# A change to a kernel

A Trainium2 kernel in raw Bass. Each change is traced through the code before it is run; then its result is given, and at the end why.

## The inputs

From the reference program:

~~~python
kernel_name = 'mk_macaron_d2_jaxref_r4_c1d1af'
~~~

The reference program's inputs, by name, type and shape:

~~~text
L0_attn_x: float32 [8, 1024, 256]
L0_attn_Wqkv_w: float32 [768, 256]
L0_attn_Wqkv_b: float32 [768]
L0_attn_out_w: float32 [256, 256]
L0_attn_out_b: float32 [256]
L0_attn_gamma_raw: float32 [16]
L0_ffn_w_gate: float32 [704, 256]
L0_ffn_w_up: float32 [704, 256]
L0_ffn_w_down: float32 [256, 704]
L1_attn_w_q: float32 [256, 256]
L1_attn_w_k: float32 [256, 256]
L1_attn_w_v: float32 [256, 256]
L1_attn_w_o: float32 [256, 256]
L1_attn_gate: float32 [16]
L1_attn_memories: float32 [4, 16, 16, 16]
L1_attn_memory_norms: float32 [4, 16, 16]
L1_ffn_W1: float32 [1024, 256]
L1_ffn_b1: float32 [1024]
L1_ffn_W2: float32 [256, 1024]
L1_ffn_b2: float32 [256]
~~~

## The kernel

This version passes the check below. Parts that the changes do not touch are left out, as marked.

~~~python
from contextlib import ExitStack
import concourse.bass as bass
from concourse import mybir
P = 128
D = 256
NT = 64
NS = 16
NF = 704
NG = 2 * NF
FF = 1024
EPS_LN = 1e-5
EPS_A = 1e-6
# ... lines 13 to 16 left out
R32 = mybir.dt.float32r
ALU = mybir.AluOpType
ACT = mybir.ActivationFunctionType
AX = mybir.AxisListType.X
def macaron(nc, x, wgu, wd, wqkv, bqkv, bv, wo0, bo0, gam, w1, b1, w2, b2, aw, awo, gate, mem, mnorm, cst, out):
    pwd = nc.dram_tensor("pw_scratch", [16, 256], F32, kind="Internal").ap()
    top = ExitStack()
    with top:
        def sb(stack, name, shape, dt=F32):
            return stack.enter_context(nc.sbuf_tensor(name, shape, dt))
        def sem(name):
            return top.enter_context(nc.semaphore("s_" + name))
        PSA = top.enter_context(nc.psum_tensor("ps", [P, 4096], F32))
        PS = [PSA[:, 512 * i:512 * i + 512] for i in range(8)]
# ... lines 31 to 39 left out
        X = sb(top, "X", [P, NT, D])
        ident = sb(top, "ident", [P, P])
        tri = sb(top, "tri", [P, P])
        par = sb(top, "par", [P, 2])
        ones = sb(top, "ones", [P, P])
# ... lines 45 to 49 left out
        rs = [sb(top, f"rs{i}", [P, 4]) for i in range(2)]
        nb = [sb(top, f"nb{i}", [P, 4]) for i in range(2)]
        XN = sb(top, "XN", [P, 4, D])
        XTH = [sb(top, f"XTH{i}", [P, 2, 512], R32) for i in range(2)]
        XTL = [sb(top, f"XTL{i}", [P, 2, 512], R32) for i in range(2)]
        xf = XN[:, :, :].rearrange("p j d -> p (j d)")
        lay0 = ExitStack()
# ... lines 57 to 67 stand in the diff
        HX = [sb(f0, f"fHX{i}", [P, NF]) for i in range(2)]
        sc = [sb(f0, f"fsc{i}", [P, 44]) for i in range(3)]
        sn = sb(f0, "fsn", [P, 44])
        rc = [sb(f0, f"frc{i}", [P, 44]) for i in range(2)]
        HT = [sb(f0, f"fHT{i}", [P, 6, P]) for i in range(2)]
        WN = sb(f0, "WN", [P, 11, D])
# ... lines 74 to 79 stand in the diff
        bq = sb(a0, "a0bq", [P, 4])
        bm = sb(a0, "a0bm", [P, 4])
        bvt = sb(a0, "a0bv", [P, D])
        bot = sb(a0, "a0bo", [P, D])
        pw = sb(a0, "a0pw", [16, 256])
        rev = sb(a0, "a0rev", [P, P])
        g1 = sb(a0, "a0g1", [16, 4])
        DT = sb(a0, "a0DT", [P, 2, 4, 64])
        KD = sb(a0, "a0KD", [P, 16])
# ... lines 89 to 100 stand in the diff
        a0tmp = [sb(a0, f"a0tmp{i}", [P, 2, 32]) for i in range(2)]
        a0S = [sb(a0, f"a0S{i}", [P, 2, 32]) for i in range(4)]
# ... lines 103 to 149 stand in the diff
        d_x = [sem(f"d_x{i}") for i in range(NS)]
        s_set = sem("set")
        s_bn, s_ag, s_ve, s_rs, s_nb = sem("bn"), sem("ag"), sem("ve"), sem("rs"), sem("nb")
        s_xn, s_xb, s_xt, s_xh, s_xl = sem("xn"), sem("xb"), sem("xt"), sem("xh"), sem("xl")
        s_xd = sem("xd")
        chunk = lambda F: (F // 16, F % 16)
        def stats(dve, S, i, k):
            F = 16 * S + i
            b = F % 2
            if k < 4:
                if S == 0 and k == 0:
                    dve.wait_ge(d_x[i], 16)
                elif k == 0:
                    dve.wait_ge(s_xd, 64 * (S - 1) + 4 * i + 4)
                t = dve.bn_stats(st[b][:, k, :], X[:, 4 * i + k, :])
                if k == 3:
                    t.then_inc(s_bn, 1)
            else:
                if k == 4:
                    dve.wait_ge(s_bn, F + 1)
                t = dve.bn_aggr(mv[b][:, k - 4, :], st[b][:, k - 4, :])
                if k == 7:
                    t.then_inc(s_ag, 1)
        def spread(pool, S, i):
            F = 16 * S + i
            b = F % 2
            pool.wait_ge(s_ag, F + 1)
            pool.tensor_scalar(ve[b][:, :], mv[b][:, :, 1], EPS_LN, None, ALU.add).then_inc(s_ve, 1)
            pool.wait_ge(s_ve, F + 1)
            pool.tensor_tensor(rs[b][:, :], ve[b][:, :], nhalf[:, :], ALU.pow).then_inc(s_rs, 1)
            pool.wait_ge(s_rs, F + 1)
            pool.tensor_tensor(nb[b][:, :], mv[b][:, :, 0], rs[b][:, :], ALU.mult).then_inc(s_nb, 1)
            pool.wait_ge(s_nb, 2 * F + 1)
            pool.tensor_scalar(nb[b][:, :], nb[b][:, :], -1.0, None, ALU.mult).then_inc(s_nb, 1)
        def norm(act, S, i):
            F = 16 * S + i
            b = F % 2
            act.wait_ge(s_nb, 2 * F + 2)
            if S in (0, 2) and i:
                act.wait_ge(s_qxv, 8 * S + i)
            elif F:
                act.wait_ge(s_xt, 2 * F)
            for j in range(4):
                t = act.activation(XN[:, j, :], X[:, 4 * i + j, :], ACT.Identity,
                                   scale=rs[b][:, j:j + 1], bias=nb[b][:, j:j + 1])
            t.then_inc(s_xn, 1)
# ... lines 196 to 200 left out
        def turn_pe(pe, F, k, bank, src):
            for j in range(4):
                t = pe.transpose(bank[:, 128 * j:128 * j + 128], src[:, D * j + 128 * k:D * j + 128 * k + 128],
                                 ident[:, :])
            t.then_inc(s_xt, 1)
# ... lines 206 to 238 left out
        s_qxam, s_qxsn, s_qxrc, s_qxv = sem("qxam"), sem("qxsn"), sem("qxrc"), sem("qxv")
        s_qxa, s_qxt, s_qxq, s_qxx = sem("qxa"), sem("qxt"), sem("qxq"), sem("qxx")
        s_gu = sem("gu")
        def x_scale(dve, S, i):
            b, g = i % 2, 8 * S + i
            dve.wait_ge(s_xn, 16 * S + i + 1)
            if i:
                dve.wait_ge(s_xl, 2 * (16 * S + i))
            dve.tensor_reduce(xam, s3(xf), AX, ALU.max, apply_absolute_value=True).then_inc(s_qxam, 1)
            dve.wait_ge(s_qxam, g + 1)
            dve.tensor_scalar(xsn[:, :], xam, 1.0 / 6.0 / NUDGE, 1e-12 / NUDGE, ALU.mult, ALU.max).then_inc(s_qxsn, 1)
            dve.tensor_scalar(xsc[b][:, :], xam, 1.0 / 6.0, 1e-12, ALU.mult, ALU.max)
            dve.wait_ge(s_qxsn, g + 1)
            dve.reciprocal(xrc[:, :], xsn[:, :]).then_inc(s_qxrc, 1)
        def x_value(pool, S, i):
            g = 8 * S + i
            pool.wait_ge(s_qxrc, g + 1)
            if i:
                pool.wait_ge(s_xt, 2 * (16 * S + i))
            pool.tensor_tensor(s3(XV[:, :]), s3(xf), cast16(xrc[:, :], 64), ALU.mult).then_inc(s_qxv, 1)
# ... lines 259 to 264 left out
        def x_grid(dve, S, i, h):
            g = 8 * S + i
            v = XV[:, 512 * h:512 * h + 512]
            dve.wait_ge(s_qxa, 2 * g + h + 1)
            step_up(dve, v, xmag).then_inc(s_qxt, 1)
            dve.wait_ge(s_qxt, 2 * g + h + 1)
            step_down(dve, v, xmag).then_inc(s_qxq, 1)
        def x_scaled(pool, S, i):
            g = 8 * S + i
            pool.wait_ge(s_qxq, 2 * g + 2)
# ... lines 275 to 284 stand in the diff
            turn_act(act, 16 * S + i, k, PS[3])
        def x_low(dve, S, i, k):
            low_dve(dve, 16 * S + i, k, PS[3])
# ... lines 288 to 318 left out
        s_wt, s_wh, s_wl, s_wdt = sem("wt"), sem("wh"), sem("wl"), sem("wdt")
# ... lines 320 to 347 left out
            def low(m):
                k, c0, n = wcol[m]
                sl = slice(128 * c0, 128 * (c0 + n))
                dve.wait_ge(s_wh, m + 1)
                dve.tensor_tensor(WGL[:, k, sl], wbank[m][:, 0:128 * n], WGH[:, k, sl].bitcast(F32),
                                  ALU.subtract).then_inc(s_wl, 1)
# ... lines 354 to 472 left out
        s_sg, s_hm, s_ham, s_hsn, s_hrc = sem("sg"), sem("hm"), sem("ham"), sem("hsn"), sem("hrc")
        s_hv, s_ha, s_hq1, s_hq2, s_hx = sem("hv"), sem("ha"), sem("hq1"), sem("hq2"), sem("hx")
        s_ht, s_he, s_dn = sem("ht"), sem("he"), sem("dn")
# ... lines 476 to 478 left out
        def ffn0_pe(pe, S):
# ... lines 480 to 492 left out
            for n in range(NT + 4):
                t = tb + n
                i, j = n // 4, n % 4
                if 4 <= n < NT + 4:
                    q = t - 4
                    pe.wait_ge(s_he, q + 1)
                    for c in range(6):
# ... lines 500 to 506 stand in the diff
                        pe.wait_ge(s_xl, 2 * (16 * S + i) + 2)
                    up(n, 0)
                if 3 <= n < NT + 3:
                    q = t - 3
                    pe.wait_ge(s_hx, q + 1)
                    if n > 3:
                        pe.wait_ge(s_xd, 64 * S + n - 3)
# ... lines 514 to 521 left out
        def ffn0_act(act, S):
            tb = 32 * S
# ... lines 524 to 530 stand in the diff
                    act.wait_ge(s_hv, q + 1)
                    if n > 1:
                        act.wait_ge(s_hq2, q)
                    act.activation(mag.bitcast(R32), V[(n - 1) % 2][:, :], ACT.Abs, scale=MAGIC).then_inc(s_ha, 1)
# ... lines 535 to 541 left out
                if n < NT:
                    act.wait_ge(s_gu, 3 * t + 2)
                    if n > 1:
                        act.wait_ge(s_hm, t - 1)
# ... lines 546 to 548 left out
                if n < NT and i + 2 < NS:
                    if j == 2:
# ... lines 551 to 556 stand in the diff
                t = tb + n
                u = n % 2
# ... lines 559 to 564 left out
                if 4 <= n < NT + 4:
                    dve.wait_ge(s_dn, t - 3)
                    dve.scalar_tensor_tensor(out=X[:, n - 4, :], in0=down, scalar=0.5,
                                             in1=X[:, n - 4, :], op0=ALU.mult, op1=ALU.add).then_inc(s_xd, 1)
# ... lines 569 to 585 stand in the diff
                    if n > 1:
                        dve.wait_ge(s_hv, t - 1)
                    dve.tensor_tensor(H[u][:, :], PSA[:, NF:NG], SG[u][:, :], ALU.mult).then_inc(s_hm, 1)
                    dve.wait_ge(s_hm, t + 1)
                    if n:
                        dve.wait_ge(s_ha, t)
                    dve.tensor_reduce(am, s3(H[u][:, :]), AX, ALU.max, apply_absolute_value=True).then_inc(s_ham, 1)
# ... lines 593 to 600 left out
        def ffn0_pool(pool, S):
            tb = 32 * S
            for n in range(NT + 2):
# ... lines 604 to 611 left out
                if 2 <= n < NT + 2:
                    q = t - 2
                    pool.wait_ge(s_hq2, q + 1)
                    if n > 3:
                        pool.wait_ge(s_ht, q - 1)
                    pool.tensor_tensor(s3(HX[n % 2][:, :]), s3(V[n % 2][:, :]), cast16(sc[(n - 2) % 3][:, :], 44),
# ... lines 618 to 634 stand in the diff
        s_pj, s_pa, s_qp, s_vp, s_vr, s_vt = sem("pj"), sem("pa"), sem("qp"), sem("vp"), sem("vr"), sem("vt")
        s_kx, s_kp, s_sc, s_am, s_it = sem("kx"), sem("kp"), sem("sc"), sem("am"), sem("it")
        s_av, s_up, s_ss, s_ye, s_op = sem("av"), sem("up"), sem("ss"), sem("ye"), sem("op")
# ... lines 638 to 640 left out
        stated = lambda j: 29 * (j // 16) + min(2 * (j % 16) + 1, 29)
# ... lines 642 to 648 stand in the diff
                    if n % 8 < 7:
                        yield ("u", n)
                if n >= 2:
                    yield ("o", n - 2)
# ... lines 653 to 659 left out
        def emptied0(kind, n, q=0):
# ... lines 661 to 664 left out
            return {"v": (s_vr, n + 1), "s": (s_am, 4 * n + q + 1),
# ... lines 666 to 681 stand in the diff
            for m in range(2):
                rows = slice(64 * m, 64 * m + 64)
                hank = bass.AP(tensor=pwd.tensor, offset=256 * m + 64, ap=[[1, 64], [512, 8], [1, 64]])
                sp.dma_start(hankel[rows, 0:512].rearrange("p (a t) -> p a t", a=8), hank).then_inc(d_hank, 16)
                last = bass.AP(tensor=pwd.tensor, offset=127, ap=[[1, 64], [256, 16], [1, 4]])
                sp.dma_start(hankel[rows, 512:576].rearrange("p (a t) -> p a t", a=16), last).then_inc(d_hank, 16)
# ... lines 688 to 751 stand in the diff
            for n in range(NT):
# ... lines 753 to 759 left out
        def attn0_pe(pe):
# ... lines 761 to 765 left out
            def turn_x(i):
                for k in range(2):
                    bank = take("t", i, k)
                    if k == 0:
                        pe.wait_ge(s_xn, 16 + i + 1)
                    turn_pe(pe, 16 + i, k, bank, xf)
            def proj(i, os):
                F = 16 + i
# ... lines 774 to 824 left out
            def grow(n):
# ... lines 826 to 830 left out
                for k in range(2):
                    for q in range(4):
                        for h in range(2 if n % 8 < 7 else 1):
                            rows, gs = slice(64 * h, 64 * h + 64), slice(32 * q, 32 * q + 32)
                            c = 128 * k + 32 * q
                            t = pe.matmul(banks[h][gs, 32 * k:32 * k + 32], a0KP[n % 2][rows, c:c + 32],
                                          Vt[n % 3][rows, 4 * k + q:256:8], start=True, stop=True,
# ... lines 838 to 844 stand in the diff
                m = n - 1
                i, j = n // 4, n % 4
                if n < NT:
                    F = 16 + i
                    ts = slice(128 * j, 128 * j + 128)
# ... lines 850 to 857 left out
                    for k in range(2):
                        t = pe.transpose(bank[:, 256 + 128 * k:384 + 128 * k], KT[i % 2][:, k, ts], ident[:, :])
# ... lines 860 to 865 stand in the diff
                if n < NT:
# ... lines 867 to 881 left out
        def attn0_act(act):
            def turn_x(i):
                if i > 1:
                    act.wait_ge(s_vp, 4 * (i - 2) + 4)
                for k in range(2):
                    turn_act(act, 16 + i, k, bank0("t", i, k))
            def proj(i, os):
# ... lines 889 to 892 left out
                for o in os:
                    bank = bank0("p", i, o)
                    act.wait_ge(s_pj, 4 * i + o + 1)
                    if o < 2:
                        act.activation(QT[w][:, o, :], bank[:, :], ACT.Identity,
                                       bias=bq[:, o:o + 1]).then_inc(s_pa, 1)
                    else:
                        act.activation(KT[w][:, o - 2, :], bank[:, :], ACT.Identity, scale=0.25, bias=bq[:, o:o + 1])
                        for m in range(2):
                            t = act.activation(KM[w][:, o - 2, :].rearrange("p (b m t) -> p b m t", b=8, m=2)[:, :, m, :],
# ... lines 903 to 913 stand in the diff
                if n < NT:
# ... lines 915 to 917 left out
                    act.activation(VK[n % 2][:, :], bank0("v", n)[:, :], ACT.Copy).then_inc(s_vr, 1)
# ... lines 919 to 932 left out
        def attn0_dve(dve):
            def low(i):
                for k in range(2):
                    low_dve(dve, 16 + i, k, bank0("t", i, k))
# ... lines 937 to 957 left out
            def state(j):
# ... lines 959 to 967 left out
                if j % 16:
                    dve.wait_ge(s_ss, masked(j))
                    for k in range(2):
                        t = dve.scalar_tensor_tensor(
                            out=a0S[u][:, k, :], in0=a0S[(j - 1) % 4][:, k, :], scalar=GQ[:, k, 63:64],
# ... lines 973 to 983 stand in the diff
                    decay(n)
# ... lines 985 to 987 left out
                if n >= 2:
# ... lines 989 to 992 left out
                    dve.tensor_tensor(X[:, p, :], bank0("o", p)[:, 0:256], X[:, p, :], ALU.add).then_inc(s_xd, 1)
                if n < NT and j == 2 and i + 2 < NS:
                    for k in range(8):
                        stats(dve, 1, i + 2, k)
                if n < NT and i + 1 < NS:
                    if j == 0:
                        low(i + 1)
                    if j == 1:
# ... lines 1001 to 1007 stand in the diff
            for n in range(NT):
# ... lines 1009 to 1013 left out
                pool.tensor_tensor(Vt[n % 3][:, :], VK[n % 2][:, 0:256], bvt[:, :], ALU.add).then_inc(s_vt, 1)
# ... lines 1015 to 1024 left out
        def attn0_end(e):
            e.wait_ge(s_op, NT)
            e.wait_ge(s_ye, NT)
            e.wait_ge(s_xd, 64 + NT)
            e.wait_ge(s_xb, NS)
        d_aw, d_a1 = sem("d_aw"), sem("d_a1")
        s_a1v, s_a1h, s_a1l, s_mb, s_g1 = sem("a1v"), sem("a1h"), sem("a1l"), sem("mb"), sem("g1")
        s_v1z, s_on = sem("v1z"), sem("on")
        d_b1, d_w = sem("d_b1"), [sem("d_w1"), sem("d_w2")]
        s_tern, s_ternp = sem("tern"), sem("ternp")
        s_u1, s_ge, s_hh, s_hl, s_d1 = sem("u1"), sem("ge"), sem("hh"), sem("hl"), sem("d1")
# ... lines 1036 to 1078 stand in the diff
        off = gt[:, 3, :].rearrange("p (a b) -> p b a", b=2)
        off = bass.AP(tensor=off.tensor, offset=off.offset, ap=[list(off.ap[0]), [1, 2], [0, 16], [2, 8]])
# ... lines 1081 to 1086 stand in the diff
            sp.dma_start(a1WO[:, :, :], awo.rearrange("(k p) n -> p k n", p=P)).then_inc(d_aw, 16)
        def attn1_set_act(act, n):
            k, cs = part1(n)
# ... lines 1090 to 1093 left out
            act.activation(a1WH[:, k, cs], a1WS[:, k, cs], ACT.Copy).then_inc(s_a1h, 1)
        def attn1_set_dve(dve, n):
# ... lines 1096 to 1127 left out
            if n > 3:
                k, cs = part1(n - 4)
                dve.wait_ge(s_a1h, n - 3)
                dve.tensor_tensor(a1WL[:, k, cs], a1WS[:, k, cs], a1WH[:, k, cs].bitcast(F32),
# ... lines 1132 to 1137 stand in the diff
            pool.memset(ON[:, :, :], 0.0).then_inc(s_v1z, 1)
            pool.wait_ge(s_v1z, 1)
            for k in range(2):
                for b in range(2):
                    rows = slice(64 * b, 64 * b + 64)
# ... lines 1143 to 1148 left out
        def ffn1_pe(pe, S):
            tb = 64 * (S - 3)
            def turn_x(i):
                F = 16 * S + i
                pe.wait_ge(s_xn, F + 1)
                for k in range(2):
                    if i:
# ... lines 1156 to 1164 stand in the diff
                if S == 5 and m == 4:
                    pe.wait_ge(n_yte, NT)
                    pe.wait_ge(s_xd, 64 * 5)
                if m < 8 * NS:
                    F = 16 * S + i
# ... lines 1170 to 1196 left out
        def ffn1_act(act, S):
            tb = 64 * (S - 3)
            def turn_x(i):
                if i > 1:
                    act.wait_ge(s_u1, tb + 8 * (i - 2) + 8)
# ... lines 1202 to 1209 stand in the diff
                i, f = m // 8, m % 8
                u, w = m % 4, m % 8
# ... lines 1212 to 1214 left out
                act.activation(Hf[u][:, :], PS[m % 2][:, :], ACT.Gelu, bias=B1[:, f:f + 1]).then_inc(s_ge, 1)
# ... lines 1216 to 1225 left out
        def ffn1_dve(dve, S):
            tb = 64 * (S - 3)
            def low(i):
                if i > 1:
# ... lines 1230 to 1239 stand in the diff
                    dve.wait_ge(s_hh, tb + m + 1)
                    dve.tensor_tensor(Hl[m % 8][:, :], Hf[m % 4][:, :], Hh[m % 8][:, :].bitcast(F32),
                                      ALU.subtract).then_inc(s_hl, 1)
                    if f == 0 and (i + 1 < NS or S == 3):
                        for k in range(8):
                            stats(dve, *chunk(16 * S + i + 1), k)
# ... lines 1246 to 1253 left out
                if q >= 0 and q % 8 == 7:
# ... lines 1255 to 1258 left out
                    for j in range(4):
                        o = PS[4 + 2 * v + j // 2][:, 256 * (j % 2):256 * (j % 2) + 256]
                        n = 4 * i + j
                        dve.scalar_tensor_tensor(out=X[:, n, :], in0=o, scalar=0.5, in1=X[:, n, :], op0=ALU.mult,
# ... lines 1263 to 1269 stand in the diff
                spread(pool, 4, 0)
                spread(pool, 4, 1)
        def store_sp(sp):
            for i in range(NS):
                sp.wait_ge(s_xd, 64 * 5 + 4 * i + 4)
# ... lines 1275 to 1325 left out
        def attn1_pe(pe):
# ... lines 1327 to 1332 left out
            def turn_x(i):
                bank = take("t", i)
                pe.wait_ge(s_xn, 64 + i + 1)
                for k in range(2):
                    turn_pe(pe, 64 + i, k, bank[:, 512 * k:512 * k + 512], xf)
            def proj(i, g):
                F = 64 + i
# ... lines 1340 to 1348 left out
            def values_keys(n):
                i, j = n // 4, n % 4
                F = 64 + i
# ... lines 1352 to 1498 left out
            def turn_x(i):
                if i > 1:
                    act.wait_ge(n_vk, 4 * (i - 2) + 4)
                for k in range(2):
                    turn_act(act, 64 + i, k, half1(k, "t", i))
# ... lines 1504 to 1573 left out
            def low(i):
                for k in range(2):
                    low_dve(dve, 64 + i, k, half1(k, "t", i))
# ... lines 1577 to 1714 left out
            attn1_sp(sp)
            store_sp(sp)
# ... lines 1717 to 1730 stand in the diff
            attn1_act(act)
            ffn1_act(act, 5)
        @block.gpsimd
# ... lines 1734 to 1741 stand in the diff
            ffn0_pool(pool, 2)
# ... lines 1743 to 1746 left out
        @block.vector
# ... lines 1748 to 1760 stand in the diff
            attn1_dve(dve)
            ffn1_dve(dve, 5)
        @block.tensor
# ... lines 1764 to 1776 stand in the diff
            attn1_pe(pe)
            ffn1_pe(pe, 5)
def kernel(L0_attn_x, L0_attn_Wqkv_w, L0_attn_Wqkv_b, L0_attn_out_w, L0_attn_out_b, L0_attn_gamma_raw,
# ... lines 1780 to 1790 left out
    wqkv = a(L0_attn_Wqkv_w).T
    wqkv = np.concatenate([wqkv[:, 0:512], wqkv[:, 512:768][:, eo]], axis=1)
# ... lines 1793 to 1826 left out
~~~

## The check

Each version is built for the chip and then run in the instruction-level simulator with its race detector on. The run must end, and the outputs must be finite and agree with the reference within bounds. A version can fail by a data race, a semaphore race, a deadlock, NaN or inf, wrong values, a read of memory that it has not written, or a refusal by the build. The simulator fills memory that was never written with NaN and refuses most reads of bytes that still belong to an earlier tile.

## Change 1, to the kernel above

~~~diff
--- before.py
+++ after.py
@@ -57,11 +57,11 @@
         WGH = sb(lay0, "WGH", [P, 2, NG], R32)
         WGL = sb(lay0, "WGL", [P, 2, NG], R32)
         WDT = sb(lay0, "WDT", [P, 6, D])
+        XV = sb(lay0, "fXV", [P, 4 * D])
+        xsc = [sb(lay0, f"fxsc{i}", [P, 64]) for i in range(2)]
+        xsn = sb(lay0, "fxsn", [P, 64])
+        xrc = sb(lay0, "fxrc", [P, 64])
         f0 = ExitStack()
-        XV = sb(f0, "fXV", [P, 4 * D])
-        xsc = [sb(f0, f"fxsc{i}", [P, 64]) for i in range(2)]
-        xsn = sb(f0, "fxsn", [P, 64])
-        xrc = sb(f0, "fxrc", [P, 64])
         SG = [sb(f0, f"fSG{i}", [P, NF]) for i in range(2)]
         H = [sb(f0, f"fH{i}", [P, NF]) for i in range(2)]
         V = [sb(f0, f"fV{i}", [P, NF]) for i in range(2)]
@@ -74,6 +74,16 @@
         WDN = sb(f0, "WDN", [P, 2, NF])
         f0.close()
         a0 = ExitStack()
+        QTb = sb(a0, "a0qt1", [P, 2, 512])
+        KMb = sb(a0, "a0km1", [P, 2, 1024])
+        KTb = sb(a0, "a0kt1", [P, 2, 512])
+        QPb = sb(a0, "a0qp1", [P, 2, 512])
+        a0A = [sb(a0, f"a0A{i}", [P, 1024]) for i in range(2)]
+        VK = [sb(a0, f"a0vk{i}", [P, 512]) for i in range(2)]
+        QT = [sb(a0, "a0qt0", [P, 2, 512]), QTb]
+        KM = [sb(a0, "a0km0", [P, 2, 1024]), KMb]
+        KT = [sb(a0, "a0kt0", [P, 2, 512]), KTb]
+        QP = [sb(a0, "a0qp0", [P, 2, 512]), QPb]
         a0WH = sb(a0, "a0wh", [P, 2, 768], R32)
         a0WL = sb(a0, "a0wl", [P, 2, 768], R32)
         a0WO = sb(a0, "a0wo", [P, 2, D])
@@ -89,12 +99,6 @@
         GQ = sb(a0, "a0GQ", [P, 2, 64])
         bdp = sb(a0, "a0bdp", [P, 32])
         par25 = sb(a0, "a0par", [P, 2])
-        QT = [sb(a0, f"a0qt{i}", [P, 2, 512]) for i in range(2)]
-        KM = [sb(a0, f"a0km{i}", [P, 2, 1024]) for i in range(2)]
-        KT = [sb(a0, f"a0kt{i}", [P, 2, 512]) for i in range(2)]
-        QP = [sb(a0, f"a0qp{i}", [P, 2, 512]) for i in range(2)]
-        a0A = [sb(a0, f"a0A{i}", [P, 1024]) for i in range(2)]
-        VK = [sb(a0, f"a0vk{i}", [P, 512]) for i in range(2)]
         Vt = [sb(a0, f"a0vt{i}", [P, D]) for i in range(3)]
         VP = [sb(a0, f"a0vp{i}", [P, 2, D]) for i in range(2)]
         a0KP = [sb(a0, f"a0kp{i}", [P, D]) for i in range(2)]
@@ -103,47 +107,53 @@
         a0YT = [sb(a0, f"a0YT{i}", [P, D]) for i in range(2)]
         a0.close()
         lay0.close()
-        lay1 = top.enter_context(ExitStack())
-        W1T = sb(lay1, "W1T", [P, 2, FF], R32)
-        W2T = sb(lay1, "W2T", [P, 8, D], R32)
-        B1 = sb(lay1, "B1", [P, 8])
-        B2 = sb(lay1, "B2", [P, D])
         f1 = ExitStack()
-        tws = [sb(f1, f"tws{i}", [P, 2048]) for i in range(2)]
-        tam = [sb(f1, f"tam{i}", [P, 64]) for i in range(2)]
-        ta1 = [sb(f1, f"ta1{i}", [P, 4]) for i in range(2)]
-        ta = [sb(f1, f"ta{i}", [P, 2048]) for i in range(2)]
         Hh = [sb(f1, f"gHh{i}", [P, 512], R32) for i in range(8)]
         Hl = [sb(f1, f"gHl{i}", [P, 512], R32) for i in range(8)]
         Hf = [sb(f1, f"gHf{i}", [P, 512]) for i in range(4)]
         f1.close()
         a1 = ExitStack()
-        a1WH = sb(a1, "a1wh", [P, 2, 768], R32)
-        a1WL = sb(a1, "a1wl", [P, 2, 768], R32)
-        a1WO = sb(a1, "a1wo", [P, 2, D])
-        MBC = sb(a1, "a1mb", [P, 2, 128])
-        TR = sb(a1, "a1tr", [P, 64])
-        ON = sb(a1, "a1on", [P, 2, 32])
-        S0 = sb(a1, "a1s0", [P, 2, 64])
-        a1S = [sb(a1, f"a1S{i}", [P, 2, 64]) for i in range(4)]
-        VP1 = [sb(a1, f"a1vp{i}", [P, 2, 288]) for i in range(2)]
-        PRY = sb(a1, "a1pry", [P, 1536])
-        RC = sb(a1, "a1rc", [P, 10, 80])
-        CF = [sb(a1, f"a1cf{i}", [P, 64]) for i in range(2)]
-        RM = [sb(a1, f"a1rm{i}", [P, 64]) for i in range(2)]
         SQ = [sb(a1, f"a1sq{i}", [P, 2, 512]) for i in range(4)]
         SK = sb(a1, "a1sk", [P, 2, 512])
         KM1 = [sb(a1, f"a1km{i}", [P, 2, 1024]) for i in range(2)]
         a1A = sb(a1, "a1A", [P, 1024])
         VK1 = [sb(a1, f"a1vk{i}", [P, 768]) for i in range(2)]
         NU = [sb(a1, f"a1nu{i}", [P, 384]) for i in range(2)]
-        L = sb(a1, "a1l", [P, 10, 384])
-        sx = [sb(a1, f"a1sx{i}", [P, 16]) for i in range(3)]
         PR2 = sb(a1, "a1P2", [P, 1024])
         a1YT = [sb(a1, f"a1YT{i}", [P, D]) for i in range(2)]
+        VP1 = [sb(a1, f"a1vp{i}", [P, 2, 288]) for i in range(2)]
+        CF = [sb(a1, f"a1cf{i}", [P, 64]) for i in range(2)]
+        RM = [sb(a1, f"a1rm{i}", [P, 64]) for i in range(2)]
+        sx = [sb(a1, f"a1sx{i}", [P, 16]) for i in range(3)]
+        a1.close()
+        lay1 = top.enter_context(ExitStack())
+        sb(lay1, "over", [P, 15880])
+        W1T = sb(lay1, "W1T", [P, 2, FF], R32)
+        W2T = sb(lay1, "W2T", [P, 8, D], R32)
+        B1 = sb(lay1, "B1", [P, 8])
+        B2 = sb(lay1, "B2", [P, D])
+        t1 = ExitStack()
+        tws = [sb(t1, f"tws{i}", [P, 2048]) for i in range(2)]
+        tam = [sb(t1, f"tam{i}", [P, 64]) for i in range(2)]
+        tsum = sb(t1, "tsum", [P, 2])
+        ta1 = [sb(t1, f"ta1{i}", [P, 4]) for i in range(2)]
+        ta = [sb(t1, f"ta{i}", [P, 512]) for i in range(2)]
+        t1.close()
+        a1w = ExitStack()
+        a1WH = sb(a1w, "a1wh", [P, 2, 768], R32)
+        a1WL = sb(a1w, "a1wl", [P, 2, 768], R32)
+        a1WO = sb(a1w, "a1wo", [P, 2, D])
+        MBC = sb(a1w, "a1mb", [P, 2, 128])
+        TR = sb(a1w, "a1tr", [P, 64])
+        ON = sb(a1w, "a1on", [P, 2, 32])
+        S0 = sb(a1w, "a1s0", [P, 2, 64])
+        a1S = [sb(a1w, f"a1S{i}", [P, 2, 64]) for i in range(4)]
+        PRY = sb(a1w, "a1pry", [P, 1536])
+        RC = sb(a1w, "a1rc", [P, 10, 80])
+        L = sb(a1w, "a1l", [P, 10, 384])
         PR = [PRY[:, 0:1024], PR2[:, :]]
         Y = [PRY[:, 1024:1280], PRY[:, 1280:1536]]
-        a1.close()
+        a1w.close()
         d_id, d_tri, d_par, d_g = sem("d_id"), sem("d_tri"), sem("d_par"), sem("d_g")
         s_g1a = sem("g1a")
         d_wgu, d_wd = [sem(f"d_wgu{i}") for i in range(4)], sem("d_wd")
@@ -275,10 +285,13 @@
             pool.tensor_tensor(s3(XV[:, :]), s3(XV[:, :]), cast16(xsc[i % 2][:, :], 64), ALU.mult).then_inc(s_qxx, 1)
         def x_turn_pe(pe, S, i, k):
             F = 16 * S + i
-            pe.wait_ge(s_qxx, 8 * S + i + 1)
+            if i < NS:
+                pe.wait_ge(s_qxx, 8 * S + i + 1)
+            else:
+                pe.wait_ge(s_xn, F + 1)
             if F or k:
                 pe.wait_ge(s_xl, 2 * F + k)
-            turn_pe(pe, F, k, PS[3], XV)
+            turn_pe(pe, F, k, PS[3], XV if i < NS else xf)
         def x_turn_act(act, S, i, k):
             if i > 1:
                 act.wait_ge(s_gu, 3 * (32 * S + 4 * (i - 2) + 3) + 3)
@@ -500,7 +513,16 @@
                         m = 128 if c < 5 else 64
                         h = pe.matmul(down, HT[n % 2][0:m, c, :], WDT[0:m, c, :], start=(c == 0), stop=(c == 5))
                     h.then_inc(s_dn, 1)
-                if n < NT and j in (2, 3) and i + 1 < NS:
+                if n == 34 and S == 0:
+                    pe.wait_ge(s_qxx, i + 2)
+                    attn0_set_pe(pe, 0)
+                if n == 38 and S == 0:
+                    pe.wait_ge(s_qxx, i + 2)
+                    attn0_set_pe(pe, 1)
+                if n == 22 and S == 2:
+                    pe.wait_ge(s_qxx, 16 + i + 2)
+                    ffn1_set_pe(pe)
+                if n < NT and j in (2, 3):
                     x_turn_pe(pe, S, i + 1, j - 2)
                 if n < NT:
                     if j == 0:
@@ -524,7 +546,9 @@
             for n in range(NT + 3):
                 t = tb + n
                 i, j = n // 4, n % 4
-                if n < NT and j in (2, 3) and i + 1 < NS:
+                if n in (34, 38) and S == 0:
+                    attn0_set_act(act, 2 + (n - 34) // 4)
+                if n < NT and j in (2, 3):
                     x_turn_act(act, S, i + 1, j - 2)
                 if 1 <= n < NT + 1:
                     q = t - 1
@@ -551,6 +575,10 @@
                         norm(act, S, i + 2)
                     if j == 3:
                         x_mag(act, S, i + 2, 0)
+                if n == NT - 4:
+                    norm(act, S + 1, 0)
+                if n in (8, 9) and S == 0:
+                    attn0_set_act(act, n - 8)
         def ffn0_dve(dve, S):
             tb = 32 * S
             for n in range(NT + 5):
@@ -569,17 +597,19 @@
                 if 2 <= n < NT + 2:
                     dve.wait_ge(s_hq1, q + 1)
                     step_down(dve, v, mag).then_inc(s_hq2, 1)
-                if n < NT and i + 1 < NS:
-                    if j < 2:
-                        x_grid(dve, S, i + 1, j)
-                    else:
-                        x_low(dve, S, i + 1, j - 2)
-                if n < NT and i + 2 < NS:
-                    if j < 3:
-                        for k in ((0, 1), (2, 3), (4, 5, 6, 7))[j]:
-                            stats(dve, S, i + 2, k)
-                    else:
-                        x_scale(dve, S, i + 2)
+                if n in when0 and S == 0:
+                    attn0_set_dve(dve, when0.index(n))
+                if n in when1 and S == 2:
+                    ffn1_set_dve(dve, when1.index(n))
+                if n < NT and j < 2 and i + 1 < NS:
+                    x_grid(dve, S, i + 1, j)
+                if n < NT and j > 1:
+                    x_low(dve, S, i + 1, j - 2)
+                if n < NT and j < 3 and i + 2 <= NS:
+                    for k in ((0, 1), (2, 3), (4, 5, 6, 7))[j]:
+                        stats(dve, *chunk(16 * S + i + 2), k)
+                if n < NT and j == 3 and i + 2 < NS:
+                    x_scale(dve, S, i + 2)
                 if n < NT:
                     dve.wait_ge(s_sg, t + 1)
                     dve.wait_ge(s_gu, 3 * t + 3)
@@ -618,17 +648,14 @@
                                        ALU.mult).then_inc(s_hx, 1)
                 if n < NT and j == 1 and i + 1 < NS:
                     x_scaled(pool, S, i + 1)
-                if n < NT and i + 2 < NS:
-                    if j == 2:
-                        spread(pool, S, i + 2)
-                    if j == 3:
-                        x_value(pool, S, i + 2)
-        def ffn0_end(e, S):
-            e.wait_ge(s_dn, 32 * S + NT)
-            e.wait_ge(s_he, 32 * S + NT)
-            e.wait_ge(s_hx, 32 * S + NT)
-            e.wait_ge(s_xd, 64 * S + NT)
-        d_wqkv, d_a0, d_pw, d_hank = sem("d_wqkv"), sem("d_a0"), sem("d_pw"), sem("d_hank")
+                if n < NT and j == 2 and i + 2 <= NS:
+                    spread(pool, *chunk(16 * S + i + 2))
+                if n < NT and j == 3 and i + 2 < NS:
+                    x_value(pool, S, i + 2)
+        def ffn0_banks(pe, S):
+            pe.wait_ge(s_hm, 32 * S + NT)
+            pe.wait_ge(s_hq2, 32 * S + NT)
+        d_wqkv, d_a0, d_pw, d_hank, d_gam = sem("d_wqkv"), sem("d_a0"), sem("d_pw"), sem("d_hank"), sem("d_gam")
         s_a0h, s_a0l, s_bm, s_ga, s_gb, s_dt, s_dte = (sem("a0h"), sem("a0l"), sem("bm"), sem("ga"), sem("gb"),
                                                       sem("dt"), sem("dte"))
         s_pz, d_vp = sem("pz"), [sem("d_vp0"), sem("d_vp1")]
@@ -642,7 +669,7 @@
         def numbered(names):
             return {name: i for i, name in enumerate(names)}
         def slots0():
-            yield from [("t", 0, 0), ("t", 0, 1), *[("p", 0, o) for o in range(4)]]
+            yield from [("p", 0, o) for o in range(4)]
             for n in range(NT + 2):
                 if n < NT:
                     yield from [("v", n), *[("s", n, q) for q in range(4)]]
@@ -666,16 +693,15 @@
                     "u": (s_ss, masked(2 * n + 1)), "o": (s_xd, 64 + n + 1)}[kind]
         hankel = QP[0][:, :, :].rearrange("p k t -> p (k t)")
         def attn0_set_sp(sp):
-            ffn0_end(sp, 0)
-            for k in range(2):
-                sp.dma_start(KM[k][:, :, :].rearrange("p k t -> p (k t)")[:, 0:768],
-                             wqkv[128 * k:128 * k + 128, :]).then_inc(d_wqkv, 16)
+            sp.dma_start(g1[:, 0:1], gam).then_inc(d_gam, 16)
             sp.dma_start(rev[:, :], cst[1]).then_inc(d_a0, 16)
             sp.dma_start(a0WO[:, :, :], wo0.rearrange("(k p) n -> p k n", p=P)).then_inc(d_a0, 16)
             sp.dma_start(bq[:, :], bqkv).then_inc(d_a0, 16)
             sp.dma_start(bvt[:, :], bv.broadcast_to([P, D])).then_inc(d_a0, 16)
             sp.dma_start(bot[:, :], bo0.broadcast_to([P, D])).then_inc(d_a0, 16)
-            sp.dma_start(g1[:, 0:1], gam).then_inc(d_a0, 16)
+            sp.wait_ge(s_wt, 12)
+            for k in range(2):
+                sp.dma_start(KM[0][:, k, 0:768], wqkv[128 * k:128 * k + 128, :]).then_inc(d_wqkv, 16)
             sp.wait_ge(s_gb, 12)
             sp.dma_start(pwd[:, :], pw[:, :]).then_inc(d_pw, 16)
             sp.wait_ge(d_pw, 16)
@@ -688,64 +714,73 @@
             for k in range(2):
                 rep = bass.AP(tensor=pwd.tensor, offset=8 * k * 256 + 128, ap=[[256, 8], [0, 16], [1, 64]])
                 sp.dma_start(GQ[:, k, :], rep).then_inc(d_hank, 16)
-        def attn0_set_act(act):
-            ffn0_end(act, 0)
-            act.wait_ge(d_wqkv, 32)
-            for k in range(2):
-                act.activation(a0WH[:, k, :], KM[k][:, :, :].rearrange("p k t -> p (k t)")[:, 0:768],
-                               ACT.Copy).then_inc(s_a0h, 1)
-            act.wait_ge(d_a0, 96)
+        def attn0_set_exp(act):
+            act.wait_ge(d_gam, 16)
             act.activation(g1[:, 1:2], g1[:, 0:1], ACT.Exp, scale=-1.0).then_inc(s_ga, 1)
             act.wait_ge(d_g, 16)
             act.activation(gt[:, 1, :], gt[:, 0, :], ACT.Exp, scale=-1.0).then_inc(s_g1a, 1)
-            act.wait_ge(s_dt, 2)
-            act.activation(DT[:, :, :, :].rearrange("p k q t -> p (k q t)"), PS[0][:, :], ACT.Copy)
-            act.activation(KD[:, :], PS[1][:, 0:64].rearrange("p (h t) -> p h t", h=16)[:, :, 0], ACT.Copy).then_inc(s_dte, 1)
-        def attn0_set_dve(dve):
-            ffn0_end(dve, 0)
-            for k in range(2):
-                dve.wait_ge(s_a0h, k + 1)
-                dve.tensor_tensor(a0WL[:, k, :], KM[k][:, :, :].rearrange("p k t -> p (k t)")[:, 0:768],
-                                  a0WH[:, k, :].bitcast(F32), ALU.subtract).then_inc(s_a0l, 1)
-            dve.wait_ge(d_a0, 96)
-            dve.wait_ge(d_par, 16)
-            dve.tensor_scalar(bq[:, 2:4], bq[:, 2:4], 0.25, None, ALU.mult).then_inc(s_bm, 1)
-            dve.wait_ge(s_bm, 1)
-            dve.tensor_tensor(bm[:, 0:2], bq[:, 2:4], par[:, 0:1].broadcast_to([P, 2]), ALU.mult)
-            dve.tensor_tensor(bm[:, 2:4], bq[:, 2:4], par[:, 1:2].broadcast_to([P, 2]), ALU.mult)
-            dve.tensor_scalar(par25[:, :], par[:, :], 0.25, None, ALU.mult).then_inc(s_bm, 1)
-            dve.tensor_copy(bdp[:, 0:16], par[:, 0:1].broadcast_to([P, 16]))
-            dve.tensor_copy(bdp[:, 16:32], par[:, 1:2].broadcast_to([P, 16])).then_inc(s_bm, 1)
-            dve.wait_ge(s_ga, 1)
-            dve.tensor_scalar(g1[:, 2:3], g1[:, 1:2], 1.0, None, ALU.add).then_inc(s_gb, 1)
-            dve.wait_ge(s_gb, 1)
-            dve.reciprocal(g1[:, 3:4], g1[:, 2:3]).then_inc(s_gb, 1)
-            dve.wait_ge(s_gb, 2)
-            dve.memset(pw[:, 0:127], 0.0).then_inc(s_gb, 1)
-            dve.memset(pw[:, 127:128], 1.0).then_inc(s_gb, 1)
-            dve.tensor_copy(pw[:, 128:129], g1[:, 3:4]).then_inc(s_gb, 1)
-            for j in range(7):
-                n = 2 ** j
-                dve.wait_ge(s_gb, 5 + j)
-                dve.tensor_scalar(pw[:, 128 + n:128 + 2 * n], pw[:, 128:128 + n], pw[:, 127 + n:128 + n], None,
-                                  ALU.mult).then_inc(s_gb, 1)
-        def attn0_set_pe(pe):
-            ffn0_end(pe, 0)
+        def attn0_set_act(act, n):
+            if n < 2:
+                act.wait_ge(d_wqkv, 32)
+                act.activation(a0WH[:, n, :], KM[0][:, n, 0:768], ACT.Copy).then_inc(s_a0h, 1)
+            if n == 2:
+                act.wait_ge(s_dt, 1)
+                act.activation(DT[:, :, :, :].rearrange("p k q t -> p (k q t)"), PS[3][:, :], ACT.Copy).then_inc(s_dte, 1)
+            if n == 3:
+                act.wait_ge(s_dt, 2)
+                act.activation(KD[:, :], PS[3][:, 0:64].rearrange("p (h t) -> p h t", h=16)[:, :, 0],
+                               ACT.Copy).then_inc(s_dte, 1)
+        when0 = (10, 11, 12, 13, 14, 15, 16, 17)
+        def attn0_set_dve(dve, n):
+            if n < 2:
+                dve.wait_ge(s_a0h, n + 1)
+                dve.tensor_tensor(a0WL[:, n, :], KM[0][:, n, 0:768], a0WH[:, n, :].bitcast(F32),
+                                  ALU.subtract).then_inc(s_a0l, 1)
+            if n == 2:
+                dve.wait_ge(d_a0, 80)
+                dve.wait_ge(d_par, 16)
+                dve.tensor_scalar(bq[:, 2:4], bq[:, 2:4], 0.25, None, ALU.mult).then_inc(s_bm, 1)
+                dve.wait_ge(s_bm, 1)
+                dve.tensor_tensor(bm[:, 0:2], bq[:, 2:4], par[:, 0:1].broadcast_to([P, 2]), ALU.mult)
+                dve.tensor_tensor(bm[:, 2:4], bq[:, 2:4], par[:, 1:2].broadcast_to([P, 2]), ALU.mult).then_inc(s_bm, 1)
+            if n == 3:
+                dve.tensor_scalar(par25[:, :], par[:, :], 0.25, None, ALU.mult)
+                dve.tensor_copy(bdp[:, 0:16], par[:, 0:1].broadcast_to([P, 16]))
+                dve.tensor_copy(bdp[:, 16:32], par[:, 1:2].broadcast_to([P, 16])).then_inc(s_bm, 1)
+            if n == 4:
+                dve.wait_ge(s_ga, 1)
+                dve.tensor_scalar(g1[:, 2:3], g1[:, 1:2], 1.0, None, ALU.add).then_inc(s_gb, 1)
+                dve.wait_ge(s_gb, 1)
+                dve.reciprocal(g1[:, 3:4], g1[:, 2:3]).then_inc(s_gb, 1)
+            if n == 5:
+                dve.wait_ge(s_gb, 2)
+                dve.memset(pw[:, 0:127], 0.0).then_inc(s_gb, 1)
+                dve.memset(pw[:, 127:128], 1.0).then_inc(s_gb, 1)
+                dve.tensor_copy(pw[:, 128:129], g1[:, 3:4]).then_inc(s_gb, 1)
+            if n > 5:
+                for j in range(0, 4) if n == 6 else range(4, 7):
+                    a = 2 ** j
+                    dve.wait_ge(s_gb, 5 + j)
+                    dve.tensor_scalar(pw[:, 128 + a:128 + 2 * a], pw[:, 128:128 + a], pw[:, 127 + a:128 + a], None,
+                                      ALU.mult).then_inc(s_gb, 1)
+        def attn0_set_pe(pe, n):
             pe.wait_ge(d_hank, 96)
-            pe.wait_ge(d_a0, 96)
-            pe.matmul(PS[0][:, :], rev[:, :], hankel[:, 0:512], start=True, stop=True).then_inc(s_dt, 1)
-            pe.matmul(PS[1][:, 0:64], rev[:, :], hankel[:, 512:576], start=True, stop=True).then_inc(s_dt, 1)
+            pe.wait_ge(d_a0, 80)
+            src = hankel[:, 0:512] if n == 0 else hankel[:, 512:576]
+            pe.matmul(PS[3][:, 0:512 if n == 0 else 64], rev[:, :], src, start=True, stop=True).then_inc(s_dt, 1)
+            pe.wait_ge(s_dte, n + 1)
         def attn0_set_pool(pool):
-            ffn0_end(pool, 0)
+            pool.wait_ge(s_qxv, 2)
             for v in VP:
                 pool.memset(v[64:128, :, 0:128], 0.0)
                 t = pool.memset(v[0:64, :, 128:256], 0.0)
             t.then_inc(s_pz, 1)
+            pool.wait_ge(s_pz, 1)
         def attn0_ready(e):
             e.wait_ge(s_a0l, 2)
             e.wait_ge(s_bm, 3)
             e.wait_ge(d_hank, 96)
-            e.wait_ge(s_dte, 1)
+            e.wait_ge(s_dte, 2)
             e.wait_ge(s_pz, 1)
         def attn0_sp(sp):
             attn0_ready(sp)
@@ -838,7 +873,7 @@
                                           skip_group_check=True)
                             if k == 1 and q == 3:
                                 t.then_inc(s_up, 1)
-            turn_x(0)
+            ffn0_banks(pe, 0)
             proj(0, (0, 1))
             proj(0, (2, 3))
             for n in range(NT + 2):
@@ -860,6 +895,8 @@
                     t.then_inc(s_kx, 1)
                 if n < NT:
                     scores(n)
+                if n == 0:
+                    pe.wait_ge(s_xd, NT)
                 if 0 <= m < NT:
                     enter(m)
                     values(m)
@@ -903,11 +940,10 @@
                                                bank[:, :].rearrange("p (b t) -> p b t", b=8), ACT.Identity,
                                                scale=par25[:, m:m + 1], bias=bm[:, 2 * m + o - 2:2 * m + o - 1])
                         t.then_inc(s_pa, 1)
-            norm(act, 1, 0)
-            turn_x(0)
             proj(0, (0, 1))
             proj(0, (2, 3))
             norm(act, 1, 1)
+            act.wait_ge(s_dn, NT)
             for n in range(NT + 1):
                 m = n - 1
                 i, j = n // 4, n % 4
@@ -973,11 +1009,8 @@
                             in1=a0tmp[j % 2][:, k, :], op0=ALU.mult, op1=ALU.add)
                     t.then_inc(s_ss, 1)
             for k in range(8):
-                stats(dve, 1, 0, k)
-            low(0)
+                stats(dve, 1, 1, k)
             late(0)
-            for k in range(8):
-                stats(dve, 1, 1, k)
             for n in range(NT + 2):
                 i, j = n // 4, n % 4
                 if n < NT:
@@ -1001,7 +1034,6 @@
                         late(i + 1)
         def attn0_pool(pool):
             attn0_ready(pool)
-            spread(pool, 1, 0)
             add_bias(pool, 1, 0, bot[:, :], 0)
             spread(pool, 1, 1)
             add_bias(pool, 1, 1, bot[:, :], 0)
@@ -1036,43 +1068,57 @@
         d_out = sem("d_out")
         LAG = 5
         def ffn1_set_sp(sp):
-            ffn0_end(sp, 2)
+            attn0_end(sp)
             sp.dma_start(B1[:, :], b1).then_inc(d_b1, 16)
             sp.dma_start(B2[:, :], b2.broadcast_to([P, D])).then_inc(d_b1, 16)
             for n, src in enumerate((w1, w2)):
                 k = 2 if n == 0 else 8
                 sp.dma_start(tws[n][:, :].rearrange("p (k n) -> p k n", k=k),
                              src.rearrange("(k p) n -> p k n", p=P)).then_inc(d_w[n], 16)
-        def ffn1_set_dve(dve):
-            ffn0_end(dve, 2)
-            for n, dst in enumerate((W1T, W2T)):
-                ws, a1_, a = tws[n], ta1[n], ta[n]
-                dve.wait_ge(d_w[n], 16)
-                dve.tensor_reduce(tam[n][:, :], ws[:, :].rearrange("p (a b) -> p a b", b=32), AX, ALU.add,
-                                  apply_absolute_value=True).then_inc(s_tern, 1)
-                dve.wait_ge(s_tern, 6 * n + 1)
-                dve.tensor_reduce(a1_[:, 0:1], tam[n][:, :], AX, ALU.add).then_inc(s_tern, 1)
-                dve.wait_ge(s_ternp, n + 1)
-                dve.tensor_scalar(a1_[:, 1:2], PS[n][:, 0:1], 1.0 / (FF * D), 1e-8, ALU.mult,
-                                  ALU.max).then_inc(s_tern, 1)
-                dve.wait_ge(s_tern, 6 * n + 3)
-                dve.tensor_scalar(a1_[:, 2:3], a1_[:, 1:2], 0.5, None, ALU.mult)
-                dve.tensor_scalar(a1_[:, 3:4], a1_[:, 1:2], -0.5, None, ALU.mult).then_inc(s_tern, 1)
-                dve.wait_ge(s_tern, 6 * n + 4)
-                dve.tensor_scalar(a[:, :], ws[:, :], a1_[:, 3:4], None, ALU.is_lt).then_inc(s_tern, 1)
-                dve.wait_ge(s_tern, 6 * n + 5)
-                dve.scalar_tensor_tensor(out=dst[:, :, :].rearrange("p k n -> p (k n)"), in0=ws[:, :],
-                                         scalar=a1_[:, 2:3], in1=a[:, :], op0=ALU.is_gt,
+        when1 = (*range(8, 16), 17, 22, *range(24, 32), 33)
+        def ffn1_set_dve(dve, step):
+            if step < 8:
+                n, c = divmod(step, 4)
+                if c == 0:
+                    dve.wait_ge(d_w[n], 16)
+                t = dve.tensor_reduce(tam[n][:, 16 * c:16 * c + 16],
+                                      tws[n][:, 512 * c:512 * c + 512].rearrange("p (a b) -> p a b", b=32), AX, ALU.add,
+                                      apply_absolute_value=True)
+                if c == 3:
+                    t.then_inc(s_tern, 1)
+            if step == 8:
+                dve.wait_ge(s_tern, 2)
+                dve.tensor_reduce(tsum[:, 0:1], tam[0][:, :], AX, ALU.add)
+                dve.tensor_reduce(tsum[:, 1:2], tam[1][:, :], AX, ALU.add).then_inc(s_tern, 1)
+            if step == 9:
+                dve.wait_ge(s_ternp, 1)
+                for n in range(2):
+                    t = dve.tensor_scalar(ta1[n][:, 1:2], PS[3][:, n:n + 1], 1.0 / (FF * D), 1e-8, ALU.mult, ALU.max)
+                t.then_inc(s_tern, 1)
+                dve.wait_ge(s_tern, 4)
+                for n in range(2):
+                    dve.tensor_scalar(ta1[n][:, 2:3], ta1[n][:, 1:2], 0.5, None, ALU.mult)
+                    t = dve.tensor_scalar(ta1[n][:, 3:4], ta1[n][:, 1:2], -0.5, None, ALU.mult)
+                t.then_inc(s_tern, 1)
+            if 10 <= step < 18:
+                n, c = divmod(step - 10, 4)
+                cs = slice(512 * c, 512 * c + 512)
+                v, a = tws[n][:, cs], ta[c % 2]
+                dst = (W1T, W2T)[n][:, :, :].rearrange("p k n -> p (k n)")[:, cs]
+                dve.wait_ge(s_tern, 5 + 2 * (step - 10))
+                dve.tensor_scalar(a[:, :], v, ta1[n][:, 3:4], None, ALU.is_lt).then_inc(s_tern, 1)
+                dve.wait_ge(s_tern, 6 + 2 * (step - 10))
+                dve.scalar_tensor_tensor(out=dst, in0=v, scalar=ta1[n][:, 2:3], in1=a[:, :], op0=ALU.is_gt,
                                          op1=ALU.subtract).then_inc(s_tern, 1)
-            dve.wait_ge(d_b1, 32)
-            dve.tensor_scalar(B2[:, :], B2[:, :], 0.5, None, ALU.mult).then_inc(s_tern, 1)
+            if step == 18:
+                dve.wait_ge(d_b1, 32)
+                dve.tensor_scalar(B2[:, :], B2[:, :], 0.5, None, ALU.mult).then_inc(s_tern, 1)
         def ffn1_set_pe(pe):
-            ffn0_end(pe, 2)
-            for n in range(2):
-                pe.wait_ge(s_tern, 6 * n + 2)
-                pe.matmul(PS[n][:, 0:1], ones[:, :], ta1[n][:, 0:1], start=True, stop=True).then_inc(s_ternp, 1)
+            pe.wait_ge(s_tern, 3)
+            pe.matmul(PS[3][:, 0:2], ones[:, :], tsum[:, :], start=True, stop=True).then_inc(s_ternp, 1)
+            pe.wait_ge(s_tern, 4)
         def ffn1_ready(e):
-            e.wait_ge(s_tern, 13)
+            e.wait_ge(s_tern, 22)
         a1WS = PRY[:, :].rearrange("p (k n) -> p k n", k=2)
         MM = VK1[0][:, 0:128].rearrange("p (a e) -> p a e", e=16)
         MN = VK1[0][:, 128:136].rearrange("p (k m) -> p k m", k=2)
@@ -1081,6 +1127,7 @@
         part1 = lambda n: (n % 2, slice(0, 512) if n < 2 else slice(512, 768))
         def attn1_set_sp(sp):
             ffn1_ready(sp)
+            sp.wait_ge(s_xd, 64 * 2 + NT)
             sp.dma_start(VK1[0][:, 0:128], mem.rearrange("p k m e -> p (k m e)")).then_inc(d_a1, 16)
             sp.dma_start(MN, mnorm).then_inc(d_a1, 16)
             sp.dma_start(a1WS, aw.rearrange("(k p) n -> p k n", p=P)).then_inc(d_aw, 16)
@@ -1132,6 +1179,7 @@
                                   ALU.subtract).then_inc(s_a1l, 1)
         def attn1_set_pool(pool):
             ffn1_ready(pool)
+            pool.wait_ge(s_xd, 64 * 2 + NT)
             pool.memset(S0[:, :, :], 0.0).then_inc(s_on, 1)
             for v in VP1:
                 pool.memset(v[:, :, :], 0.0)
@@ -1156,9 +1204,11 @@
                         pe.wait_ge(s_xl, 2 * F - 1 + k)
                     turn_pe(pe, F, k, PS[2 + k], xf)
             if S == 3:
-                turn_x(0)
+                ffn0_banks(pe, 2)
             for m in range(8 * NS + LAG):
                 i, f = m // 8, m % 8
+                if S == 3 and m == LAG:
+                    pe.wait_ge(s_xd, 64 * 2 + NT)
                 if S == 5 and m == 0:
                     for s, v in emptied1(*order1[(len(order1) - 1) // 3 * 3]):
                         pe.wait_ge(s, v)
@@ -1202,8 +1252,7 @@
                 for k in range(2):
                     turn_act(act, 16 * S + i, k, PS[2 + k])
             if S == 3:
-                norm(act, 3, 0)
-                turn_x(0)
+                act.wait_ge(s_dn, 64 + NT)
             else:
                 act.wait_ge(n_mo, NT)
             for m in range(8 * NS):
@@ -1230,10 +1279,6 @@
                     dve.wait_ge(s_u1, tb + 8 * (i - 2) + 8)
                 for k in range(2):
                     low_dve(dve, 16 * S + i, k, PS[2 + k])
-            if S == 3:
-                for k in range(8):
-                    stats(dve, 3, 0, k)
-                low(0)
             for m in range(8 * NS + LAG):
                 i, f = m // 8, m % 8
                 if m < 8 * NS:
@@ -1263,7 +1308,7 @@
                                                  op1=ALU.add).then_inc(s_xd, 1)
         def ffn1_pool(pool, S):
             for i in range(NS):
-                if S == 3 or i:
+                if i:
                     spread(pool, S, i)
                 add_bias(pool, S, i, B2[:, :], 0)
             if S == 3:
@@ -1717,14 +1762,13 @@
         @block.scalar
         def _(act):
             start_act(act)
+            attn0_set_exp(act)
             ffn0_act(act, 0)
-            attn0_set_act(act)
             attn0_ready(act)
             attn0_act(act)
             attn0_end(act)
             before_act(act, 2)
             ffn0_act(act, 2)
-            ffn0_end(act, 2)
             ffn1_ready(act)
             ffn1_act(act, 3)
             attn1_ready(act)
@@ -1734,8 +1778,8 @@
         def _(pool):
             set_pool(pool)
             start_pool(pool)
+            attn0_set_pool(pool)
             ffn0_pool(pool, 0)
-            attn0_set_pool(pool)
             attn0_pool(pool)
             attn0_end(pool)
             before_pool(pool, 2)
@@ -1748,13 +1792,11 @@
         def _(dve):
             start_dve(dve)
             ffn0_dve(dve, 0)
-            attn0_set_dve(dve)
             attn0_ready(dve)
             attn0_dve(dve)
             attn0_end(dve)
             before_dve(dve, 2)
             ffn0_dve(dve, 2)
-            ffn1_set_dve(dve)
             ffn1_ready(dve)
             ffn1_dve(dve, 3)
             attn1_ready(dve)
@@ -1764,13 +1806,11 @@
         def _(pe):
             start_pe(pe)
             ffn0_pe(pe, 0)
-            attn0_set_pe(pe)
             attn0_ready(pe)
             attn0_pe(pe)
             attn0_end(pe)
             before_pe(pe, 2)
             ffn0_pe(pe, 2)
-            ffn1_set_pe(pe)
             ffn1_ready(pe)
             ffn1_pe(pe, 3)
             attn1_ready(pe)
~~~

### Trace

1. The diff, hunk by hunk.
- XV, xsc, xsn, xrc move from f0 to lay0.
- a0 is reordered: QTb, KMb, KTb, QPb, a0A and VK come first, then QT0, KM0, KT0, QP0, then a0WH onward.
- f1 and a1 start at lay0's base. lay1 begins with a filler "over" of 15880 words, then W1T, W2T, B1, B2, then t1 or a1w.
- x_turn accepts i = NS, which is chunk 0 of S+1, from xf.
- ffn0_pe/act/dve/pool gain setup pieces, and norm, stats and spread of the next chunk. ffn0_end becomes ffn0_banks.
- slots0 drops the two first "t" slots. attn0_set_* is cut into steps, with d_gam new and d_a0 now 80.
- attn0_pe/act/dve/pool lose chunk 0's turn.
- ffn1_set_* is cut into 19 steps (s_tern 22). attn1_set_* waits s_xd 192. ffn1_* loses chunk 0's turn. The engine blocks are reordered.

2. Early a0 writes against f0, in words. f0: SG, H, V and HX end at 5632, sc, sn and rc at 5896, HT at 7432, WN at 10248, WDN at 11656. a0: QTb 0-1024, KMb to 3072, KTb to 4096, QPb to 5120, a0A to 7168, VK to 8192, QT0 to 9216, KM0 to 11264, KT0 to 12288, QP0 to 13312, and the rest above. During ffn0 the setup writes KM0, QP0 (hankel), a0WH/WL, a0WO, bq, bm, bvt, bot, pw, rev, g1, DT, KD, GQ, bdp, par25 and VP. Only KM0 meets f0, in WN and WDN, which are weight staging. `sp.wait_ge(s_wt, 12)` precedes its DMA. The lines that raise s_wt are left out; wcol suggests six groups for wgu and WDT has six chunks, so 12 fits.

3. The low part of a0 while ffn0 drains. ACT writes QT0, KT0 and KM0 in proj(0), all off the live f0. VK and a0A lie over HX, rc and HT; `act.wait_ge(s_dn, NT)` follows proj(0), and s_dn 64 means HT, and behind it V, H and SG, are finished with. proj(1) comes later on ACT. DVE's own ffn0 loop already waits for the last s_dn.

4. Setup counts. s_gb: 2 at step 4, 3 at step 5, 7 in steps 6 and 7, giving 12, as SP waits. s_bm: 1, 2, 3. d_a0: rev, wo0, bq, bvt, bot give 80. d_hank: 4 + 2 DMAs give 96. s_a0h at ACT n = 8, 9 precedes DVE n = 10, 11. s_dte reaches 2 as attn0_ready asks. Closed.

5. PS[3] at n = 34 and 38. Could DVE still be reading chunk 8's half? At n = 32 PE has waited s_xl 2*8+2 = 18, which frees chunk 8's half, and at n = 34 it waits s_qxx 10, behind chunk 9's x_scale, x_mag and x_grid, so the bank is empty. PE then waits s_dte 1 and ACT supplies it at the top of n = 34, before x_turn_act, which needs PE's next transposes. No cycle. The same holds at n = 38 with s_xl 20 and s_qxx 11.

6. PS[3] at n = 22, S = 2. PE waits s_qxx 23, then s_tern 3 (steps 3, 7, 8, the last at DVE n = 17), then s_tern 4 from DVE n = 22. Does DVE need ACT's n = 22, which sits behind x_turn? DVE's s_dn need is met by PE's down earlier in n = 22. Its step_down is for t-2, whose s_ha came from ACT n = 21. `dve.wait_ge(s_ha, t)` comes after the setup. No deadlock. Later steps: step 10 waits 5 and 6, step 17 waits 19 and 20 and ends at 21, step 18 gives 22. when1 has 8+2+8+1 = 19 entries, matching.

7. The next chunk's turn. DVE stats at n = 56-58 run chunk(16S+16) = (S+1, 0), waiting s_xd 64S+4; pool spreads at n = 58. ACT norms at n = 60, waiting s_xt 2F = 32, raised by PE n = 59; that implies x_value(15) has read XN. PE at n = 62 waits s_xn 17 and s_xl 32. turn_act overwrites XTH[0] after s_gu 3*59+3 = 180, the end of chunk 14. attn0's norm(1, 1) then waits s_xt 34, which matches. mv[0] is free because x_scale(15) waited s_xn 16.

8. lay1 against f0 in S = 2. lay0 without f0 is 7168 + 1280 = 8448 words, so HT ends at 8448 + 7432 = 15880, exactly the filler. W1T to B2 occupy 15880-20240, over WN, WDN and just past; tws, ta and tsum lie above f0's end 20104. Staging is not needed in S = 2. SP waits attn0_end before the DMAs, so the a0 bytes there are done. This holds if the allocator does not pad sc, sn and rc; nothing printed says it does.

9. f1, a1 and a1w. f1 is 10240 words and a1 is 15536, both below 15880. VK1[0] starts at 10240, just past f1, so mem can load during ffn1; `sp.wait_ge(s_xd, 64 * 2 + NT)` guards H beneath, and pool waits likewise for VP1. Hf, Hh and Hl are written after ACT's s_dn 128. PRY and L lie over tws, guarded by s_tern 22.

10. Space. Top: 16770 through ones; lines 45-49 are left out, estimated at 140 words for nhalf, gt, st, mv, ve; rs, nb, XN, XTH, XTL bring 22046. a1w ends at 20240 + 10784 = 31024. The sum is 53070 words = 212280 bytes, against about 208 KiB. The old peak was 30680 words in lay1. It fits by about 700 bytes.

11. PSUM handover. ffn0_banks waits s_hm and s_hq2, which empties gu and mag; PE already waited for s_he. `down` stays in use until s_xd. In ffn1, m < LAG uses PS[0] to PS[3], and s_xd 192 is waited at m = LAG. In attn0 the s_xd wait stands after scores(0). Could p, v or s of n = 0 hit down's bank first? bank0, take and down's address are left out, so this stays open. The Trainium skill's PSUM page calls any two-engine overlap on a bank and quadrant an error, so this is where a race would sit.

12. Weighing. Semaphore totals, buffer overlays and waiting cycles all close. The riskiest new access is PE's first attn0 writes beside DVE's last reads of `down`, ordered by ffn0_banks and the s_xd wait after scores(0). The exact HT/W1T boundary and the space margin come next. No printed line shows a fault, so a pass is forecast.

Verdict before the run: it passes the check (chance of passing: 70 in 100).

### Result

The version failed with a data race.

~~~text
RaceCondition: Single-core race (core 0)
WRITE(W1T) without proper synchronization with prior op WRITE(fHT1) which is Activation instruction #827, but this WRITE is only synchronized with Activation instructions through #824.
Prior Instruction I-2982 : ACT Activation wait:S[s_dn]>=84 out=[dt.float32@fHT1_set:[[768, 128], [1, 768]]] in=[dt.float32@ps_set+3072:[[4096, 128], [1, 768]], 0, 1, 0] func=ActivationFunctionType.Copy  update:S[s_he]++1
Current Instruction I-14081 : DVE TensorScalarPtr wait:S[s_tern]>=6 out=[dt.float32r@W1T_set:[[2048, 128], [1, 512]]] in=[dt.float32@tws0_set:[[2048, 128], [1, 512]], dt.float32@ta10_set+2:[[4, 128], [1, 1]], dt.float32@ta0_set:[[512, 128], [1, 512]]] op0=AluOpType.is_gt reverse0=False op1=AluOpType.subtract reverse1=False apply_transpose=False is_tensor_scalar_addr=False is_scalar_tensor_tensor=True is_tensor_tensor_scan=False negate_second_output=False  update:S[s_tern]++1
~~~

## Trying a fix

The filler `over` is 24 words short. The prior write, ACT's copy into fHT1, waits s_dn 84; the current one, DVE's first 512-word write to W1T, waits s_tern 6, step 10 at n = 24. They should share no byte. Step 8 got 15880 only without padding. The six 44-word tiles fsc, fsn and frc take 176 bytes each; rounded up to a likely multiple of 32 they take 192, or 48 words, adding 24 words. Thus fHT1 ends at 8448 + 7456 = 15904, while the change put W1T at 15880. The repair must start W1T past HT. A wait would not do: the early setup shares ffn0's run, and HT stays live to its end. Other printed overlays keep their order after the shift: KM0 and QP0 clear HT, and a1 ends at 15536.

~~~diff
--- before.py
+++ after.py
@@ -128,5 +128,5 @@
         a1.close()
         lay1 = top.enter_context(ExitStack())
-        sb(lay1, "over", [P, 15880])
+        sb(lay1, "over", [P, 15904])
         W1T = sb(lay1, "W1T", [P, 2, FF], R32)
         W2T = sb(lay1, "W2T", [P, 8, D], R32)
~~~

W1T then begins exactly where the padded fHT1 ends, and W2T to B2 still cover only finished staging. The tws tiles begin at 20264, past f0's padded end 20128. The peak grows by 96 bytes; with about 136 bytes of likely padding in the small top tiles it is near 212512 of about 212,800. The counts stay as they were. The main risk is a later race, in the ffn1 or attn1 overlays, which this one hid. Chance of passing: 82 in 100.

The patched version passed the check.

The run confirms that 24 more words close the overlap and that the larger total builds; the patched version was not run on a chip. So the overlap was at most 24 words. That it comes from rounding each size up to a multiple of 32 bytes is inferred, as no allocator line is printed. It does not prove 212512 bytes, which rests on estimates for left-out lines. The patch cures the fault and gives up only 96 bytes. "W2T to B2 still cover only finished staging" is false: B2 ends at 20264, past f0's padded end 20128, in words that f0 never used.

## Why change 1 failed

Before the change, `ffn0_end(dve, 2)` ran ahead of every W1T write, so sharing bytes with ffn0's buffers was harmless. The rule is the code's: a buffer may be written early only where it overlaps no live one. The chip would be harmed by the code's own order (not run): ffn0's later copies into HT1 would overwrite finished words of W1T.

The trace in hindsight. Step 8 is the step that went wrong. It reached the exact boundary and then closed it with "This holds if the allocator does not pad sc, sn and rc; nothing printed says it does." The lack of a printed rule served as proof of no padding. The shapes `[P, 44]` were the warning, since the margin was zero words. Step 2's ends for the f0 tiles from sc to WDN leave out the same rounding, which does no harm there, since KM0 still starts well past HT. The code also showed the cost of a miss, since when1 writes W1T from n = 24 while HT stays in use for some 40 more tiles.

Step 12 repeated the error in saying that the buffer overlays "all close"; it ranked this boundary behind the PSUM handover of `down` and forecast a pass. The patched version leaves that handover unchanged, and it raised no report there. Step 10's byte total also counts no padding, so its margin of about 700 bytes is not firm; the patched version, 24 words larger, did build.

Step 9 is also wrong that PRY and L lie over tws: by the printed sizes tws fills the first 4096 words after B2, PRY starts at word 4608 and meets only ta, and L at word 6944 meets nothing of t1. It is a1WH through S0 that lie over tws, and the wait for s_tern 22 covers them, so this slip did no harm. The other counts checked here, for s_tern, when1 and a1w, hold.

To carry over. Where a filler of fixed size places a new buffer next to a live one and the removed wait had covered them, do not trust a margin of zero words unless the filler counts every tensor below at the size that the allocator gives it.
